# A change to a kernel

A Trainium2 kernel in raw Bass. Each change is traced through the code before it is run; then its result is given, and at the end why.

## The inputs

From the reference program:

~~~python
kernel_name = 'mk_xattn_ffn_d1_seqx_r8_3459d7'
~~~

The reference program's inputs, by name, type and shape:

~~~text
x: float32 [4, 256, 256]
ctx_512: float32 [4, 64, 64]
L0_xattn_Wq: float32 [2048, 256]
L0_xattn_w_kc_q: float32 [16, 128, 192]
L0_xattn_w_kc_kv: float32 [16, 128, 64]
L0_xattn_W_qr: float32 [16, 192, 64]
L0_xattn_W_kr: float32 [16, 64, 64]
L0_xattn_Wo: float32 [256, 2048]
L0_ffn_router_weight: float32 [64, 256]
L0_ffn_e_bias: float32 [64]
L0_ffn_w_gate: float32 [64, 256, 88]
L0_ffn_w_up: float32 [64, 256, 88]
L0_ffn_w_down: float32 [64, 88, 256]
L0_ffn_sh_gate: float32 [256, 88]
L0_ffn_sh_up: float32 [256, 88]
L0_ffn_sh_down: float32 [88, 256]
~~~

## The kernel

This version passes the check below.

~~~python
import concourse.bass as bass
from concourse import mybir
from contextlib import ExitStack
P = 128
BATCH, SEQ, DIM = 4, 256, 256
TOK = BATCH * SEQ
TILES = TOK // P
TPB = SEQ // P
KEYS, DC = 64, 64
HEADS, HK, DQ, RK = 16, 128, 192, 64
PAIRS = HEADS // 2
QC = 2
QP = DQ // QC
CH = DIM // P
EXP, GRP, EPG = 64, 8, 8
TOPG, TOPK, FF = 4, 8, 88
CAP = 128
SCALE = 2.5
EPS = 1e-5
OUTS = 4
WARM = 3
NSUM = 4
TABLE = [m % 4 if m < 48 else m % 3 if m < 60 else m % 2 for m in range(EXP)]
CLOSING = (3, 2, 0, 1)
BIG = 3.0e38
PICKED = 2048.0
FAR = CAP - PICKED
NOROW = 2.0 * EXP * CAP
ROW = DIM + EXP + 4
C_NUM = DIM + EXP
C_IDENT = 0
C_KEY = C_IDENT + P
C_TOK = C_KEY + EXP
C_COS = C_TOK + TILES
C_SIN = C_COS + DC
C_TRI = C_SIN + DC
C_ALL = C_TRI + P
def program(nc, a, out, dbg):
    f32, f16, u32 = mybir.dt.float32, mybir.dt.float16, mybir.dt.uint32
    ALU, ACT, AX = mybir.AluOpType, mybir.ActivationFunctionType, mybir.AxisListType
    ctx = ExitStack()
    with ctx:
        def sb(name, shape, dt=f32):
            return ctx.enter_context(nc.sbuf_tensor(name, shape, dt))
        def sem(name):
            return ctx.enter_context(nc.semaphore(name))
        xe_table = nc.dram_tensor("xe_table", (EXP * CAP, ROW), f32, kind="Internal").ap()
        sums = [nc.dram_tensor(f"sums{s}", (TOK + CAP, DIM), f32, kind="Internal").ap() for s in range(NSUM)]
        const = sb("const", [P, C_ALL])
        x = sb("x", [P, TILES, DIM])
        hn = sb("hn", [P, TILES, ROW])
        hnT = sb("hnT", [P, CH, TOK])
        bd = sb("bd", [P, BATCH, 2, KEYS])
        g_sb = sb("g_sb", [P, CH, BATCH, PAIRS, P])
        v_sb = sb("v_sb", [P, BATCH, PAIRS, DIM])
        region = sb("region", [P, 26624])
        small = sb("small", [P, 2048])
        near16 = sb("near16", [P, P], f16)
        ones16 = sb("ones16", [P, P], f16)
        def view(base, off, *dims):
            n = 1
            for d in dims:
                n *= d
            ap = base[:, off:off + n]
            if len(dims) == 2:
                ap = ap.rearrange("p (a b) -> p a b", b=dims[1])
            if len(dims) == 3:
                ap = ap.rearrange("p (a b c) -> p a b c", b=dims[1], c=dims[2])
            if len(dims) == 4:
                ap = ap.rearrange("p (a b c d) -> p a b c d", b=dims[1], c=dims[2], d=dims[3])
            return ap
        wkcq = view(region, 0, HEADS, QC, HK)
        wqr = view(region, 4096, HEADS, QC, RK)
        wkr = view(region, 6144, PAIRS, 2, DC)
        a_sb = view(region, 8192, PAIRS, HK)
        e_sb = view(region, 10240, HEADS, DC)
        wkv = view(region, 11264, HEADS, DC)
        wq = view(region, 12288, HEADS, DIM)
        wo = view(region, 16384, HEADS, DIM)
        c_sb = view(region, 20480, PAIRS, DIM)
        f_sb = view(region, 22528, PAIRS, DIM)
        ctx_sb = view(region, 24576, 2, DC)
        kvr = view(region, 24704, 2, 2 * DC)
        kvt = view(region, 24960, 2, DC)
        p_sb = view(region, 4864, 2, HEADS * KEYS)
        pt_sb = view(region, 6912, 2, PAIRS, P)
        WG = EPG * CH * 2 * FF
        WD = EPG * DIM
        WSLOTS = 4
        w_at = [12288, 12288 + WG + WD, 0, WG + WD]
        wgu_sb = [view(region, o, EPG, CH, 2 * FF) for o in w_at]
        wdn_sb = [view(region, o + WG, EPG, DIM) for o in w_at]
        h_sh = view(region, 22016, TOK)
        empty = view(region, 26240 - ROW, ROW)
        zeros = view(region, 26240, DIM)
        g_flat = g_sb[:, :, :, :, :].rearrange("p a b c d -> p (a b c d)")
        v_flat = v_sb[:, :, :, :].rearrange("p a b c -> p (a b c)")
        XS = 3
        xe = [view(g_flat, s * GRP * ROW, GRP, ROW) for s in range(XS)]
        xt = [view(v_flat, s * 512, 2, CH, CAP) for s in range(2)]
        sg = [view(v_flat, 1024 + s * 256, 2, FF) for s in range(2)]
        hw = [view(v_flat, 1536 + s * 256, 2, FF) for s in range(2)]
        ht = [view(v_flat, 2048 + s * 256, 2, CAP) for s in range(2)]
        YS = 4
        ysb = [view(v_flat, 2560 + s * 512, 2, DIM) for s in range(YS)]
        sg_sh = view(v_flat, 4608, 512)
        SLOT = GRP * ROW
        acc = [view(g_flat, 2 * SLOT, TILES, DIM), view(g_flat, SLOT, TILES, DIM), view(g_flat, 0, TILES, DIM),
               view(v_flat, 5120, TILES, DIM)]
        at = [0]
        def take(*dims):
            n = 1
            for d in dims:
                n *= d
            v = view(small, at[0], *dims)
            at[0] += n
            return v
        rmax, rsum = take(2, HEADS), take(2, HEADS)
        stats, mv = take(TILES, 6), take(TILES, 2)
        veps, lnv, rs0, rs1, rstd = take(TILES), take(TILES), take(TILES), take(TILES), take(TILES)
        ebias = take(EXP)
        el, sc = take(EXP), take(EXP)
        s0 = take(EXP + 1)
        pair = take(GRP, EPG * (EPG - 1) // 2)
        gsum = take(2 * GRP)
        top4 = take(2 * 8)
        msk = take(EXP)
        rep = take(EXP + 1)
        top8, key8 = take(8), take(TOPK)
        wsum = take(TILES)
        key, keys = take(EXP), take(EXP)
        shw = view(region, 25536, 2 * CH, FF)
        shd = view(region, 24064, DIM)
        rw = view(region, 25216, CH, EXP)
        pick16 = region[:, 24320:24576].bitcast(f16).rearrange("p (t e) -> p t e", e=EXP)
        assert at[0] <= 2048
        rows8 = sb("rows8", [P, TILES * TOPK], u32)
        ident = const[:, C_IDENT:C_IDENT + P]
        bank = [ctx.enter_context(nc.psum_tensor(f"bank{i}", [P, 512], f32)) for i in range(8)]
        names = ("ld_const ld_x ld_ctx ld_wqr0 ld_wqr1 ld_wkr ld_wkcq0 ld_wkcq1 ld_wq0 ld_wq1 ld_wkv ld_wo ld_router ld_sh ld_empty "
                 "wkr_zero filled zeroed ctx_roped bd_zero zero_ok num_ok prep_mm prep_act prep_dve stats1 rstd1 hn1 "
                 "scores nmax expd probs pt pt_sb attn x_ok stats2 rstd2 hn2 "
                 "hn2T hn2T_sb logits elog pick slot_read rows weights spread "
                 "sh_gu sh_act sh_h sh_dn sh_added "
                 "tx xt_ok gu silu h th ht_ok dn y_ok "
                 "added outd d_chain a_chain small_ok").split()
        S = {n: sem(n) for n in names}
        s_w = [sem(f"ld_expert{s}") for s in range(WSLOTS)]
        s_xe = [[sem(f"ld_rows{s}_{pr}") for pr in range(4)] for s in range(XS)]
        s_sum = [sem(f"summed{s}") for s in range(NSUM)]
        s_acc = [[sem(f"ld_sums{s}_{q}") for q in range(OUTS)] for s in range(NSUM)]
        def sums_after(m, s):
            return 16 * TABLE[:max(m, 0)].count(s)
        block = ctx.enter_context(nc.Block())
        TPV = 2 * PAIRS
        items = ([("A", n) for n in range(2)] + [("K", 0)] + [("E", n) for n in range(2)]
                 + [("C", n) for n in range(4)] + [("G", n) for n in range(12)]
                 + [("H", n) for n in range(4)] + [("G", n) for n in range(12, 16)]
                 + [("F", n) for n in range(4)] + [("V", n) for n in range(TPV)])
        NI = len(items)
        NV = NI - 4 - TPV
        bank_of = [n % 8 if n < NV else 4 + (n - NV) % 4 for n in range(NI)]
        by_act = [n < 13 or n % 2 == 0 for n, it in enumerate(items[:NV])]
        by_act += [j % 3 == 0 for j in range(4 + TPV)]
        def out_by(n):
            a = sum(by_act[:n + 1])
            return a, n + 1 - a
        def move_out(eng, kind, j, n, copy, done):
            b = bank[bank_of[n]]
            if kind == "K":
                eng.wait_ge(S["bd_zero"], 1)
                src = b[:, 0:256].rearrange("p (b k) -> p b k", b=BATCH)
                copy(bd[0:DC, :, 0, :], src[0:DC])
                copy(bd[DC:P, :, 1, :], src[DC:P]).then_inc(done, 1)
            if kind == "A":
                copy(a_sb[:, 4 * j:4 * j + 4, :], b[:, :].rearrange("p (a k) -> p a k", a=4)).then_inc(done, 1)
            if kind == "E":
                copy(e_sb[:, 8 * j:8 * j + 8, :], b[:, :].rearrange("p (h d) -> p h d", d=DC)).then_inc(done, 1)
            if kind == "C":
                copy(c_sb[:, 2 * j:2 * j + 2, :], b[:, :].rearrange("p (a m) -> p a m", a=2)).then_inc(done, 1)
            if kind == "F":
                copy(f_sb[:, 2 * j:2 * j + 2, :], b[:, :].rearrange("p (a m) -> p a m", a=2)).then_inc(done, 1)
            if kind == "H":
                copy(hnT[:, :, 2 * j * P:(2 * j + 2) * P],
                     b[:, :].rearrange("p (c m) -> p c m", c=CH)).then_inc(done, 1)
            if kind == "G":
                copy(g_sb[:, j % 2, :, j // 2, :], b[:, :].rearrange("p (b k) -> p b k", b=BATCH)).then_inc(done, 1)
            if kind == "V":
                copy(v_sb[:, 2 * (j % 2):2 * (j % 2) + 2, j // 2, :],
                     b[:, :].rearrange("p (b m) -> p b m", b=2)).then_inc(done, 1)
        @block.sync
        def _(sp):
            for j in range(2):
                hs = slice(8 * j, 8 * j + 8)
                sp.dma_start(wqr[0:QP, hs, :, :], a["wqr"][:, hs, :, :]).then_inc(S[f"ld_wqr{j}"], 16)
                sp.dma_start(wkcq[0:QP, hs, :, :], a["wkcq"][:, hs, :, :]).then_inc(S[f"ld_wkcq{j}"], 16)
                if j == 0:
                    sp.dma_start(ctx_sb[:, :, :], a["ctx"]).then_inc(S["ld_ctx"], 16)
                    sp.dma_start(const[:, :], a["const"]).then_inc(S["ld_const"], 16)
            sp.wait_ge(S["wkr_zero"], 1)
            for h2 in range(2):
                hs = slice(h2 * RK, (h2 + 1) * RK)
                sp.dma_start(wkr[hs, :, h2, :], a["wkr"][hs]).then_inc(S["ld_wkr"], 16)
            for j in range(2):
                hs = slice(8 * j, 8 * j + 8)
                sp.dma_start(wq[:, hs, :], a["wq"][:, hs, :]).then_inc(S[f"ld_wq{j}"], 16)
            sp.dma_start(x[:, :, :], a["x"].rearrange("(t p) m -> p t m", p=P)).then_inc(S["ld_x"], 16)
            sp.dma_start(wkv[:, :, :], a["wkv"]).then_inc(S["ld_wkv"], 16)
            sp.dma_start(wo[:, :, :], a["wo"]).then_inc(S["ld_wo"], 16)
            sp.dma_start(rw[:, :, :], a["rw"]).then_inc(S["ld_router"], 16)
            sp.dma_start(ebias, a["ebias"]).then_inc(S["ld_router"], 16)
            sp.dma_start(shw[:, :, :], a["shw"]).then_inc(S["ld_sh"], 16)
            sp.dma_start(empty, a["empty"]).then_inc(S["ld_empty"], 16)
            sp.wait_ge(S["ld_empty"], 16)
            for i in range(EPG):
                sp.dma_start(xe_table[i * GRP * CAP:(i + 1) * GRP * CAP, :].rearrange("(s g) m -> s g m", g=GRP),
                             empty.unsqueeze(1).to_broadcast([P, GRP, ROW])).then_inc(S["filled"], 16)
            sp.wait_ge(S["zero_ok"], 1)
            for s in range(NSUM):
                sp.dma_start(sums[s].rearrange("(t p) m -> p t m", p=P),
                             zeros.unsqueeze(1).to_broadcast([P, TILES + 1, DIM])).then_inc(S["zeroed"], 16)
            def load_weights(n):
                i, pr = n // 4, n % 4
                s, gs = i % WSLOTS, slice(2 * pr, 2 * pr + 2)
                sp.dma_start(wgu_sb[s][:, gs], a["wgu"][i, :, gs]).then_inc(s_w[s], 16)
                sp.dma_start(wdn_sb[s][0:FF, gs], a["wdn"][i, :, gs]).then_inc(s_w[s], 16)
            def load_rows(n):
                i, pr = n // 4, n % 4
                gs = slice(2 * pr, 2 * pr + 2)
                src = xe_table[i * GRP * CAP:(i + 1) * GRP * CAP, :].rearrange("(s g) m -> s g m", g=GRP)
                sp.dma_start(xe[i % XS][:, gs, :], src[:, gs, :]).then_inc(s_xe[i % XS][pr], 16)
            sp.wait_ge(S["prep_mm"], NI)
            sp.dma_start(shd[0:FF, :], a["shd"]).then_inc(S["ld_sh"], 16)
            for n in range(3 * 4):
                load_weights(n)
            sp.wait_ge(S["attn"], TILES)
            for n in range(3 * 4, 4 * 4):
                load_weights(n)
            sp.wait_ge(S["spread"], 16 * TILES * TOPK)
            for n in range(4 * XS):
                load_rows(n)
            LAG = 3
            for n in range(EXP // 2):
                if n + 4 * WSLOTS < EXP // 2:
                    sp.wait_ge(S["dn"], n + 1)
                    load_weights(n + 4 * WSLOTS)
                m = n - LAG
                if m >= 0 and m + 4 * XS < EXP // 2:
                    for s in range(NSUM):
                        sp.wait_ge(s_sum[s], sums_after(2 * m + 2, s))
                    load_rows(m + 4 * XS)
            for s in CLOSING:
                for r in range(NSUM) if s != CLOSING[0] else ():
                    sp.wait_ge(s_sum[r], sums_after(EXP - EPG, r))
                sp.wait_ge(s_sum[s], sums_after(EXP, s))
                for q in range(OUTS):
                    ts = slice(q * TILES // OUTS, (q + 1) * TILES // OUTS)
                    sp.dma_start(acc[s][:, ts, :],
                                 sums[s][0:TOK, :].rearrange("(t p) m -> p t m", p=P)[:, ts, :]).then_inc(s_acc[s][q], 16)
            for q in range(OUTS):
                ts = slice(q * TILES // OUTS, (q + 1) * TILES // OUTS)
                sp.wait_ge(S["added"], (NSUM - 1) * OUTS + q + 1)
                sp.dma_start(out.rearrange("(t p) m -> p t m", p=P)[:, ts, :], x[:, ts, :]).then_inc(S["outd"], 16)
            sp.wait_ge(S["outd"], 16 * OUTS)
        @block.tensor
        def _(pe):
            mm, tr = nc.tensor.matmul, nc.tensor.transpose
            def settle(n):
                act, dve = out_by(n)
                pe.wait_ge(S["prep_act"], act)
                if dve:
                    pe.wait_ge(S["prep_dve"], dve)
            def scores(t):
                if t >= 2:
                    pe.wait_ge(S["expd"], t - 1)
                for half in range(2):
                    if t == 0:
                        settle(NV - 5 if half == 0 else NV - 1)
                    for c in range(CH):
                        last = mm(bank[2 * (t % 2) + half][:, :], hnT[:, c, t * P:(t + 1) * P],
                                  g_sb[:, c, t // TPB, 4 * half:4 * half + 4, :].rearrange("p a b -> p (a b)"),
                                  start=(c == 0), stop=(c == CH - 1))
                last.then_inc(S["scores"], 1)
            pe.wait_ge(S["bd_zero"], 1)
            for w in range(WARM):
                mm(bank[0][:, :], bd[:, 0].rearrange("p h k -> p (h k)"), bd[:, :, :, :].rearrange("p b h k -> p (b h k)"),
                   start=True, stop=True)
            seen = set()
            for n, (kind, j) in enumerate(items):
                b = bank[bank_of[n]]
                if n == NV:
                    scores(0)
                if n == NV + 8:
                    scores(1)
                if n >= 8:
                    settle(n - 8 if n < NV else max(n - 4, NV - 1))
                first = kind not in seen
                seen.add(kind)
                if kind == "K":
                    pe.wait_ge(S["ctx_roped"], 1)
                    pe.wait_ge(S["ld_const"], 16)
                    for c in range(2):
                        last = tr(b[:, c * P:(c + 1) * P], kvr[:, c, :], ident)
                if kind == "A":
                    pe.wait_ge(S[f"ld_wqr{j}"], 16)
                    pe.wait_ge(S[f"ld_wkcq{j}"], 16)
                    for q in range(4):
                        for c in range(QC):
                            for h2 in range(2):
                                h = 8 * j + 2 * q + h2
                                last = mm(b[h2 * RK:(h2 + 1) * RK, q * HK:(q + 1) * HK], wqr[0:QP, h, c, :],
                                          wkcq[0:QP, h, c, :], start=(c == 0), stop=(c == QC - 1))
                if kind == "E":
                    if first:
                        pe.wait_ge(S["ld_wkr"], 32)
                    settle(items.index(("A", j)))
                    for q in range(4):
                        p = 4 * j + q
                        last = mm(b[:, q * P:(q + 1) * P], a_sb[:, p, :], wkr[:, p, :, :].rearrange("p a d -> p (a d)"),
                                  start=True, stop=True)
                if kind == "C":
                    settle(items.index(("E", j // 2)))
                    pe.wait_ge(S[f"ld_wq{j // 2}"], 16)
                    for q in range(2):
                        for h2 in range(2):
                            h = 4 * j + 2 * q + h2
                            last = mm(b[h2 * DC:(h2 + 1) * DC, q * DIM:(q + 1) * DIM], e_sb[:, h, :], wq[:, h, :],
                                      start=True, stop=True)
                if kind == "F":
                    if first:
                        pe.wait_ge(S["ld_wkv"], 16)
                        pe.wait_ge(S["ld_wo"], 16)
                    for q in range(2):
                        for h2 in range(2):
                            h = 4 * j + 2 * q + h2
                            last = mm(b[h2 * DC:(h2 + 1) * DC, q * DIM:(q + 1) * DIM], wkv[:, h, :], wo[:, h, :],
                                      start=True, stop=True)
                if kind == "H":
                    pe.wait_ge(S["hn1"], 2 * j + 2)
                    for q in range(2):
                        for c in range(CH):
                            o = (c * 2 + q) * P
                            last = tr(b[:, o:o + P], hn[:, 2 * j + q, c * P:(c + 1) * P], ident)
                if kind == "G":
                    p, c = j // 2, j % 2
                    settle(items.index(("C", p // 2)))
                    last = mm(b[:, :], c_sb[:, p, c * P:(c + 1) * P],
                              bd[:, :, :, :].rearrange("p b h k -> p (b h k)"), start=True, stop=True)
                if kind == "V":
                    p, bp = j // 2, j % 2
                    for q in range(2):
                        last = mm(b[:, q * DIM:(q + 1) * DIM],
                                  bd[:, 2 * bp + q, :, :].rearrange("p h k -> p (h k)"),
                                  f_sb[:, p, :], start=True, stop=True)
                last.then_inc(S["prep_mm"], 1)
            def turn_probs(t):
                pe.wait_ge(S["probs"], t + 1)
                if t:
                    pe.wait_ge(S["pt_sb"], 2 * t)
                for half in range(2):
                    if t == 0:
                        settle(NI - 4 + half)
                    for q in range(4):
                        p = 4 * half + q
                        last = tr(bank[4 + half][:, q * P:(q + 1) * P], p_sb[:, t % 2, p * P:(p + 1) * P], ident)
                    last.then_inc(S["pt"], 1)
            def attend(t, half):
                if half == 0 and t:
                    pe.wait_ge(S["x_ok"], t)
                if half == 0 and t >= 3:
                    pe.wait_ge(S["slot_read"], t - 2)
                if t == 0:
                    settle(NI - 1)
                pe.wait_ge(S["pt_sb"], 2 * t + 1 + half)
                for p in range(4 * half, 4 * half + 4):
                    last = mm(bank[6][:, 0:DIM], pt_sb[:, t % 2, p, :], v_sb[:, t // TPB, p, :],
                              start=(p == 0), stop=(p == PAIRS - 1))
                return last
            turned, routed = [0], [0]
            def bank7_read():
                if turned[0]:
                    pe.wait_ge(S["hn2T_sb"], turned[0])
                if routed[0]:
                    pe.wait_ge(S["elog"], routed[0])
            def turn_hn2(t):
                pe.wait_ge(S["hn2"], t + 1)
                bank7_read()
                for c in range(CH):
                    last = tr(bank[7][:, c * P:(c + 1) * P], hn[:, t, c * P:(c + 1) * P], ident)
                last.then_inc(S["hn2T"], 1)
                turned[0] = t + 1
            def route_logits(t):
                bank7_read()
                if t == 0:
                    pe.wait_ge(S["ld_router"], 32)
                for c in range(CH):
                    last = mm(bank[7][:, 256:256 + EXP], hnT[:, c, t * P:(t + 1) * P], rw[:, c, :],
                              start=(c == 0), stop=(c == CH - 1))
                last.then_inc(S["logits"], 1)
                routed[0] = t + 1
            def slot_numbers(t):
                pe.wait_ge(S["pick"], t + 1)
                if t >= TILES - 2:
                    pe.wait_ge(S["slot_read"], t)
                    pe.wait_ge(S["x_ok"], TILES)
                o = bank[6][:, 256:256 + EXP]
                last = mm(o, near16[:, :], pick16[:, t, :], start=True, stop=(t == 0))
                for q in range(t):
                    last = mm(o, ones16[:, :], pick16[:, q, :], start=False, stop=(q == t - 1))
                return last
            def shared_gate_up(half):
                if half == 0:
                    pe.wait_ge(S["ld_sh"], 32)
                    pe.wait_ge(S["expd"], TILES)
                pe.wait_ge(S["hn2T_sb"], 4 * half + 4)
                for gu in range(2):
                    for c in range(CH):
                        last = mm(bank[2 * half + gu][0:FF, :], shw[:, gu * CH + c, :],
                                  hnT[:, c, half * 512:(half + 1) * 512], start=(c == 0), stop=(c == CH - 1))
                last.then_inc(S["sh_gu"], 1)
            for t in range(TILES + 2):
                if t < TILES:
                    turn_probs(t)
                if t + 2 < TILES:
                    scores(t + 2)
                if t < TILES:
                    last = attend(t, 0)
                if t >= TILES:
                    shared_gate_up(t - TILES)
                if 1 <= t <= TILES:
                    turn_hn2(t - 1)
                if t < TILES:
                    last = attend(t, 1)
                if t == TILES:
                    route_logits(t - 1)
                if t >= 2:
                    last = slot_numbers(t - 2)
                last.then_inc(S["attn"], 1)
                if 1 <= t < TILES:
                    route_logits(t - 1)
            for t in range(TILES):
                if t % 4 == 0:
                    pe.wait_ge(S["sh_h"], t // 4 + 1)
                if t == 0:
                    pe.wait_ge(S["pt_sb"], 2 * TILES)
                b = bank[(4, 5, 2, 3)[t // 2]]
                last = mm(b[:, (t % 2) * DIM:(t % 2 + 1) * DIM], h_sh[0:FF, t * P:(t + 1) * P], shd[0:FF, :],
                          start=True, stop=True)
                if t % 2:
                    last.then_inc(S["sh_dn"], 1)
            def turn_rows(n):
                i, pr = n // 4, n % 4
                pe.wait_ge(s_xe[i % XS][pr], 16 * (i // XS + 1))
                if n >= 2:
                    pe.wait_ge(S["xt_ok"], n - 1)
                for q in range(2):
                    for c in range(CH):
                        last = tr(bank[n % 2][:, (q * CH + c) * P:(q * CH + c + 1) * P],
                                  xe[i % XS][:, 2 * pr + q, c * P:(c + 1) * P], ident)
                last.then_inc(S["tx"], 1)
            def gate_up(n):
                i, pr = n // 4, n % 4
                if pr == 0:
                    pe.wait_ge(s_w[i % WSLOTS], 16 * EPG * (i // WSLOTS + 1))
                pe.wait_ge(S["xt_ok"], n + 1)
                if n >= 2:
                    pe.wait_ge(S["h"], n - 1)
                for q in range(2):
                    for c in range(CH):
                        last = mm(bank[2 + n % 2][:, q * 2 * FF:(q + 1) * 2 * FF], xt[n % 2][:, q, c, :],
                                  wgu_sb[i % WSLOTS][:, 2 * pr + q, c, :], start=(c == 0), stop=(c == CH - 1))
                last.then_inc(S["gu"], 1)
            def turn_hidden(n):
                pe.wait_ge(S["h"], n + 1)
                if n >= 2:
                    pe.wait_ge(S["ht_ok"], n - 1)
                for q in range(2):
                    last = tr(bank[4 + n % 2][0:FF, q * CAP:(q + 1) * CAP], hw[n % 2][:, q, :], ident)
                last.then_inc(S["th"], 1)
            def down(n):
                i, pr = n // 4, n % 4
                pe.wait_ge(S["ht_ok"], n + 1)
                if n >= 2:
                    pe.wait_ge(S["y_ok"], n - 1)
                for q in range(2):
                    last = mm(bank[6 + n % 2][:, q * DIM:(q + 1) * DIM], ht[n % 2][0:FF, q, :],
                              wdn_sb[i % WSLOTS][0:FF, 2 * pr + q, :], start=True, stop=True)
                last.then_inc(S["dn"], 1)
            pe.wait_ge(S["sh_added"], TILES // 2)
            pe.wait_ge(S["slot_read"], TILES)
            NP = EXP // 2
            for n in range(NP + 3):
                if n < NP:
                    turn_rows(n)
                if 2 <= n < NP + 2:
                    turn_hidden(n - 2)
                if 1 <= n < NP + 1:
                    gate_up(n - 1)
                if n >= 3:
                    down(n - 3)
        @block.scalar
        def _(act):
            A = nc.scalar.activation
            nc.scalar.preload_act_table_set("natural_log_exp_and_others")
            def copy_out(o, i):
                return A(o, i, ACT.Copy)
            def rsqrt_seed(ts, ready, n, done):
                act.wait_ge(ready, n)
                A(lnv[:, ts], veps[:, ts], ACT.Ln, scale=-2.0).then_inc(S["a_chain"], 1)
                act.wait_ge(S["a_chain"], n)
                A(rs0[:, ts], lnv[:, ts], ACT.Exp, scale=-0.5).then_inc(done, 1)
            def exp_scores(t, h0=0, h1=HEADS):
                if h0 == 0:
                    act.wait_ge(S["nmax"], t + 1)
                    if t >= 2:
                        act.wait_ge(S["pt"], 2 * (t - 1))
                for h in range(h0, h1):
                    last = A(p_sb[:, t % 2, h * KEYS:(h + 1) * KEYS],
                             bank[2 * (t % 2) + h // 8][:, h % 8 * KEYS:(h % 8 + 1) * KEYS], ACT.Exp,
                             bias=rmax[:, t % 2, h:h + 1], accum_out=rsum[:, t % 2, h:h + 1])
                if h1 == HEADS:
                    last.then_inc(S["expd"], 1)
            for n, (kind, j) in enumerate(items):
                if n == 11:
                    rsqrt_seed(slice(0, TILES), S["stats1"], 1, S["rstd1"])
                if by_act[n]:
                    act.wait_ge(S["prep_mm"], n + 1)
                    move_out(act, kind, j, n, copy_out, S["prep_act"])
                if n >= NV and by_act[n]:
                    q = (n - NV) // 3
                    if q < 6:
                        exp_scores(q // 4, 4 * (q % 4), 4 * (q % 4) + 4)
            exp_scores(1, 8)
            for t in range(TILES + 1):
                if t < TILES:
                    for half in range(2):
                        act.wait_ge(S["pt"], 2 * t + half + 1)
                        if t >= 2:
                            act.wait_ge(S["attn"], t - 1)
                        A(pt_sb[:, t % 2, 4 * half:4 * half + 4, :],
                          bank[4 + half][:, :].rearrange("p (a b) -> p a b", b=P), ACT.Copy).then_inc(S["pt_sb"], 1)
                if t >= 1:
                    act.wait_ge(S["stats2"], t)
                    A(lnv[:, t - 1:t], veps[:, t - 1:t], ACT.Ln, scale=-2.0).then_inc(S["a_chain"], 1)
                    act.wait_ge(S["a_chain"], t + 1)
                    A(rs0[:, t - 1:t], lnv[:, t - 1:t], ACT.Exp, scale=-0.5).then_inc(S["rstd2"], 1)
                if t >= 1:
                    act.wait_ge(S["hn2T"], t)
                    act.wait_ge(S["scores"], t)
                    A(hnT[:, :, (t - 1) * P:t * P], bank[7][:, 0:DIM].rearrange("p (c q) -> p c q", c=CH),
                      ACT.Copy).then_inc(S["hn2T_sb"], 1)
                if t + 2 < TILES:
                    exp_scores(t + 2, 0, 8)
                if t >= 1:
                    act.wait_ge(S["logits"], t)
                    if t >= 2:
                        act.wait_ge(S["pick"], t - 1)
                    A(el, bank[7][:, 256:256 + EXP], ACT.Exp, scale=-1.0).then_inc(S["elog"], 1)
                if t + 2 < TILES:
                    exp_scores(t + 2, 8, 16)
            for half in range(2):
                act.wait_ge(S["sh_gu"], half + 1)
                if half:
                    act.wait_ge(S["sh_h"], half)
                A(sg_sh[0:FF, :], bank[2 * half][0:FF, :], ACT.Silu).then_inc(S["sh_act"], 1)
            def rows_out(n):
                act.wait_ge(S["tx"], n + 1)
                if n >= 2:
                    act.wait_ge(S["gu"], n - 1)
                A(xt[n % 2], bank[n % 2][:, :].rearrange("p (q c s) -> p q c s", q=2, c=CH),
                  ACT.Copy).then_inc(S["xt_ok"], 1)
            def hidden_out(n):
                act.wait_ge(S["th"], n + 1)
                if n >= 2:
                    act.wait_ge(S["dn"], n - 1)
                A(ht[n % 2][0:FF], bank[4 + n % 2][0:FF, 0:2 * CAP].rearrange("p (q s) -> p q s", q=2),
                  ACT.Copy).then_inc(S["ht_ok"], 1)
            def silu(n):
                act.wait_ge(S["gu"], n + 1)
                if n >= 2:
                    act.wait_ge(S["h"], n - 1)
                A(sg[n % 2], bank[2 + n % 2][:, 0:4 * FF].rearrange("p (q u f) -> p q u f", q=2, u=2)[:, :, 0, :],
                  ACT.Silu).then_inc(S["silu"], 1)
            NP = EXP // 2
            for n in range(NP + 2):
                if n < NP:
                    rows_out(n)
                if n >= 2:
                    hidden_out(n - 2)
                if 1 <= n < NP + 1:
                    silu(n - 1)
        @block.vector
        def _(dve):
            V = nc.vector
            n_chain = [0]
            def then(ins):
                n_chain[0] += 1
                ins.then_inc(S["d_chain"], 1)
                dve.wait_ge(S["d_chain"], n_chain[0])
            def mark(ins):
                n_chain[0] += 1
                ins.then_inc(S["d_chain"], 1)
                return n_chain[0]
            def after(value):
                dve.wait_ge(S["d_chain"], value)
            V.memset(bd[:, :, :, :], 0.0).then_inc(S["bd_zero"], 1)
            V.memset(wkr, 0.0).then_inc(S["wkr_zero"], 1)
            V.memset(zeros, 0.0).then_inc(S["zero_ok"], 1)
            V.memset(ones16[:, :], 1.0)
            V.memset(hn[:, :, C_NUM:ROW], 0.0)
            V.memset(top4, BIG)
            V.memset(s0[:, EXP:EXP + 1], 1e-20)
            V.memset(rep[:, EXP:EXP + 1], -BIG)
            then(V.memset(gsum, BIG))
            dve.wait_ge(S["ld_ctx"], 16)
            dve.wait_ge(S["ld_const"], 16)
            V.tensor_copy(near16[:, :], const[:, C_TRI:C_TRI + P])
            V.tensor_copy(hn[:, :, C_NUM].bitcast(u32), const[:, C_TOK:C_TOK + TILES])
            cosv, sinv = const[:, C_COS:C_COS + DC], const[:, C_SIN:C_SIN + DC]
            hd = DC // 2
            for c in range(2):
                V.tensor_tensor(kvt[:, c, 0:hd], ctx_sb[:, c, hd:DC], sinv[:, 0:hd], ALU.mult)
                V.tensor_tensor(kvt[:, c, hd:DC], ctx_sb[:, c, 0:hd], sinv[:, hd:DC], ALU.mult)
                then(V.tensor_tensor(kvr[:, c, 0:DC], ctx_sb[:, c, :], cosv, ALU.mult))
                then(V.tensor_tensor(kvr[:, c, 0:DC], kvr[:, c, 0:DC], kvt[:, c, :], ALU.add))
                last = V.tensor_copy(kvr[:, c, DC:2 * DC], kvr[:, c, 0:DC])
            last.then_inc(S["ctx_roped"], 1)
            def ln_stats(t):
                then(V.bn_stats(stats[:, t, :], x[:, t, :]))
                return V.bn_aggr(mv[:, t, :], stats[:, t, :])
            def refine(ts):
                then(V.tensor_tensor(rs1[:, ts], rs0[:, ts], veps[:, ts], ALU.mult))
                then(V.tensor_tensor(rs1[:, ts], rs1[:, ts], rs0[:, ts], ALU.mult))
                then(V.scalar_tensor_tensor(rstd[:, ts], rs1[:, ts], 1.5, rs0[:, ts], ALU.add, ALU.mult))
            dve.wait_ge(S["ld_x"], 16)
            for t in range(TILES):
                last = ln_stats(t)
            then(last)
            V.tensor_scalar(veps, mv[:, :, 1], EPS, -0.5, ALU.add, ALU.mult).then_inc(S["stats1"], 1)
            dve.wait_ge(S["rstd1"], 1)
            refine(slice(0, TILES))
            for t in range(TILES):
                V.tensor_scalar(hn[:, t, 0:DIM], x[:, t, :], mv[:, t, 0:1], rstd[:, t:t + 1],
                                ALU.subtract, ALU.mult).then_inc(S["hn1"], 1)
            def softmax_max(t, half):
                if half == 0:
                    dve.wait_ge(S["scores"], t + 1)
                    if t >= 2:
                        dve.wait_ge(S["expd"], t - 1)
                last = V.tensor_reduce(rmax[:, t % 2, 8 * half:8 * half + 8],
                                       bank[2 * (t % 2) + half][:, :].rearrange("p (h k) -> p h k", h=8),
                                       AX.X, ALU.max, negate=True)
                if half == 1:
                    last.then_inc(S["nmax"], 1)
            heads = p_sb.rearrange("p b (h k) -> p b h k", h=HEADS)
            for n, (kind, j) in enumerate(items):
                if not by_act[n]:
                    dve.wait_ge(S["prep_mm"], n + 1)
                    move_out(dve, kind, j, n, V.tensor_copy, S["prep_dve"])
                if n == NV:
                    softmax_max(0, 0)
                    softmax_max(0, 1)
                if n == NV + 13:
                    dve.wait_ge(S["expd"], 1)
                    then(V.reciprocal(rsum[:, 0, :], rsum[:, 0, :]))
                    V.tensor_tensor(heads[:, 0], heads[:, 0],
                                    rsum[:, 0, :].unsqueeze(2).to_broadcast([P, HEADS, KEYS]),
                                    ALU.mult).then_inc(S["probs"], 1)
                if n == NV + 8:
                    softmax_max(1, 0)
                    softmax_max(1, 1)
            for t in range(TILES + 3):
                at1 = t - 1 if 1 <= t <= TILES else None
                pk = t - 2 if 2 <= t < TILES + 2 else None
                pl = t - 3 if t >= 3 else None
                nm = t + 1 if t + 1 < TILES else None
                mx = t + 2 if t + 2 < TILES else None
                if t:
                    dve.wait_ge(S["attn"], t)
                if pl is not None:
                    num = bank[6][:, 256:256 + EXP]
                    q = mark(V.scalar_tensor_tensor(key, num, -float(GRP), const[:, C_KEY:C_KEY + EXP],
                                                    ALU.mult, ALU.add))
                if at1 is not None:
                    V.tensor_tensor(x[:, at1, :], x[:, at1, :], bank[6][:, 0:DIM], ALU.add).then_inc(S["x_ok"], 1)
                if pl is not None:
                    after(q)
                    V.scalar_tensor_tensor(keys, num, FAR, key, ALU.is_lt, ALU.mult).then_inc(S["slot_read"], 1)
                if at1 is not None:
                    dve.wait_ge(S["x_ok"], at1 + 1)
                    a1 = mark(V.bn_stats(stats[:, at1, :], x[:, at1, :]))
                if pl is not None:
                    dve.wait_ge(S["slot_read"], pl + 1)
                    q = mark(V.max(key8, keys))
                if at1 is not None:
                    after(a1)
                    a1 = mark(V.bn_aggr(mv[:, at1, :], stats[:, at1, :]))
                if pl is not None:
                    after(q)
                    V.tensor_scalar(rows8[:, pl * TOPK:(pl + 1) * TOPK], key8, -1.0, NOROW, ALU.mult, ALU.add
                                    ).then_inc(S["rows"], 1)
                if at1 is not None:
                    after(a1)
                    V.tensor_scalar(veps[:, at1:at1 + 1], mv[:, at1, 1:2], EPS, -0.5, ALU.add, ALU.mult
                                    ).then_inc(S["stats2"], 1)
                if pk is not None:
                    dve.wait_ge(S["elog"], pk + 1)
                    p = mark(V.tensor_scalar_add(s0[:, 0:EXP], el, 1.0))
                if pk is not None:
                    after(p)
                    p = mark(V.reciprocal(s0[:, 0:EXP], s0[:, 0:EXP]))
                if pk is not None:
                    after(p)
                    p = mark(V.tensor_tensor(sc, s0[:, 0:EXP], ebias, ALU.add))
                if pk is not None:
                    after(p)
                    g = sc.rearrange("p (g e) -> p g e", g=GRP)
                    o = 0
                    for d in range(1, EPG):
                        last = V.tensor_tensor(pair[:, :, o:o + EPG - d], g[:, :, 0:EPG - d], g[:, :, d:EPG], ALU.add)
                        o += EPG - d
                    p = mark(last)
                if nm is not None:
                    dve.wait_ge(S["expd"], nm + 1)
                    n = mark(V.reciprocal(rsum[:, nm % 2, :], rsum[:, nm % 2, :]))
                if pk is not None:
                    after(p)
                    p = mark(V.tensor_reduce(gsum[:, 0:GRP], pair, AX.X, ALU.max))
                if nm is not None:
                    after(n)
                    V.tensor_tensor(heads[:, nm % 2], heads[:, nm % 2],
                                    rsum[:, nm % 2, :].unsqueeze(2).to_broadcast([P, HEADS, KEYS]),
                                    ALU.mult).then_inc(S["probs"], 1)
                if at1 is not None:
                    dve.wait_ge(S["rstd2"], at1 + 1)
                    ts = slice(at1, at1 + 1)
                    a1 = mark(V.scalar_tensor_tensor(rs1[:, ts], rs0[:, ts], veps[:, ts], rs0[:, ts],
                                                     ALU.mult, ALU.mult))
                if pk is not None:
                    after(p)
                    p = mark(V.max(top4[:, 0:8], gsum[:, 0:GRP]))
                if at1 is not None:
                    after(a1)
                    a1 = mark(V.scalar_tensor_tensor(rstd[:, ts], rs1[:, ts], 1.5, rs0[:, ts], ALU.add, ALU.mult))
                if pk is not None:
                    after(p)
                    p = mark(V.match_replace(rep[:, 0:2 * GRP], top4.rearrange("p (a b) -> p a b", b=8)[:, :, 0:TOPG],
                                             gsum, -BIG))
                if at1 is not None:
                    after(a1)
                    V.tensor_scalar(hn[:, at1, 0:DIM], x[:, at1, :], mv[:, at1, 0:1], rstd[:, at1:at1 + 1],
                                    ALU.subtract, ALU.mult).then_inc(S["hn2"], 1)
                if pk is not None:
                    after(p)
                    p = mark(V.scalar_tensor_tensor(msk.rearrange("p (g e) -> p g e", g=GRP),
                                                    rep[:, 0:GRP].unsqueeze(2).to_broadcast([P, GRP, EPG]), -BIG, g,
                                                    ALU.is_equal, ALU.mult))
                if mx is not None:
                    softmax_max(mx, 0)
                if pk is not None:
                    after(p)
                    p = mark(V.max(top8, msk))
                if mx is not None:
                    softmax_max(mx, 1)
                if pk is not None:
                    after(p)
                    p = mark(V.match_replace(rep[:, 0:EXP], top8, msk, -BIG))
                if pk is not None:
                    after(p)
                    V.tensor_single_scalar(pick16[:, pk, :], rep[:, 0:EXP], -BIG, ALU.is_equal).then_inc(S["pick"], 1)
                    then(V.scalar_tensor_tensor(s0, rep, -BIG, s0, ALU.is_equal, ALU.mult,
                                                accum_out=wsum[:, pk:pk + 1]))
                    then(V.reciprocal(wsum[:, pk:pk + 1], wsum[:, pk:pk + 1]))
                    V.tensor_scalar(hn[:, pk, DIM:DIM + EXP], s0[:, 0:EXP], wsum[:, pk:pk + 1], SCALE,
                                    ALU.mult, ALU.mult).then_inc(S["weights"], 1)
            for half in range(2):
                dve.wait_ge(S["sh_act"], half + 1)
                V.tensor_tensor(h_sh[0:FF, half * 512:(half + 1) * 512], sg_sh[0:FF, :], bank[2 * half + 1][0:FF, :],
                                ALU.mult).then_inc(S["sh_h"], 1)
            for j in range(TILES // 2):
                dve.wait_ge(S["sh_dn"], j + 1)
                b = bank[(4, 5, 2, 3)[j]]
                V.tensor_tensor(x[:, 2 * j:2 * j + 2, :], x[:, 2 * j:2 * j + 2, :],
                                b[:, :].rearrange("p (t m) -> p t m", t=2), ALU.add).then_inc(S["sh_added"], 1)
            def hidden(n):
                i, pr = n // 4, n % 4
                dve.wait_ge(S["silu"], n + 1)
                if n >= 2:
                    dve.wait_ge(S["th"], n - 1)
                for q in range(2):
                    g = 2 * pr + q
                    last = V.scalar_tensor_tensor(
                        hw[n % 2][:, q, :], sg[n % 2][:, q, :],
                        xe[i % XS][:, g, DIM + GRP * g + i:DIM + GRP * g + i + 1],
                        bank[2 + n % 2][:, (2 * q + 1) * FF:(2 * q + 2) * FF], ALU.mult, ALU.mult)
                last.then_inc(S["h"], 1)
            def y_out(n):
                dve.wait_ge(S["dn"], n + 1)
                for s in range(NSUM):
                    if sums_after(2 * (n - YS + 1), s) > 0:
                        dve.wait_ge(s_sum[s], sums_after(2 * (n - YS + 1), s))
                V.tensor_copy(ysb[n % YS], bank[6 + n % 2][:, :].rearrange("p (q m) -> p q m", q=2)
                              ).then_inc(S["y_ok"], 1)
            def add_sums(k, q):
                s, ts = CLOSING[k], slice(q * TILES // OUTS, (q + 1) * TILES // OUTS)
                dve.wait_ge(s_acc[s][q], 16)
                if k:
                    dve.wait_ge(S["added"], (k - 1) * OUTS + q + 1)
                V.tensor_tensor(x[:, ts, :], x[:, ts, :], acc[s][:, ts, :], ALU.add).then_inc(S["added"], 1)
            NP = EXP // 2
            for n in range(1, NP + 3):
                if n < NP + 1:
                    hidden(n - 1)
                if n >= 3:
                    y_out(n - 3)
                q = n - (NP + 3 - OUTS)
                if q >= 0:
                    add_sums(0, q)
            for k in range(1, NSUM):
                for q in range(OUTS):
                    add_sums(k, q)
        @block.gpsimd
        def _(pool):
            G = nc.gpsimd
            pool.wait_ge(S["filled"], 16 * EPG)
            for t in range(TILES):
                pool.wait_ge(S["rows"], t + 1)
                pool.wait_ge(S["weights"], t + 1)
                for m in range(t * TOPK, (t + 1) * TOPK):
                    G.indirect_dma_start(
                        out=xe_table[:, :], out_offset=bass.IndirectOffsetOnAxis(ap=rows8[:, m:m + 1], axis=0),
                        in_=hn[:, t, :], in_offset=None,
                        bounds_check=EXP * CAP - 1, oob_is_err=False).then_inc(S["spread"], 16)
            pool.wait_ge(S["zeroed"], 16 * NSUM)
            for n in range(EXP // 2):
                i, pr = n // 4, n % 4
                pool.wait_ge(S["y_ok"], n + 1)
                for q in range(2):
                    m = 2 * n + q
                    s = TABLE[m]
                    if sums_after(m, s):
                        pool.wait_ge(s_sum[s], sums_after(m, s))
                    G.indirect_dma_start(
                        out=sums[s][:, :],
                        out_offset=bass.IndirectOffsetOnAxis(
                            ap=xe[i % XS][:, 2 * pr + q, C_NUM:C_NUM + 1].bitcast(u32), axis=0),
                        in_=ysb[n % YS][:, q, :], in_offset=None, compute_op=ALU.add).then_inc(s_sum[s], 16)
def constants():
    import numpy as np
    c = np.zeros((P, C_ALL), np.float32)
    c[:, C_IDENT:C_IDENT + P] = np.eye(P)
    e = np.arange(EXP)
    c[:, C_KEY:C_KEY + EXP] = NOROW - ((e % EPG) * GRP * CAP + e // EPG) - GRP * PICKED
    c[:, C_TOK:C_TOK + TILES] = np.arange(P)[:, None] + P * np.arange(TILES)
    inv = (1.0 / np.float32(10000.0) ** (np.arange(0, DC, 2, dtype=np.float32) / np.float32(DC))).astype(np.float32)
    fr = np.arange(KEYS, dtype=np.float32)[:, None] * inv[None, :]
    cos, sin = np.repeat(np.cos(fr), 2, -1), np.repeat(np.sin(fr), 2, -1)
    sin[:, :DC // 2] *= -1.0
    c[:, C_COS:C_COS + DC] = np.tile(cos, (P // KEYS, 1))
    c[:, C_SIN:C_SIN + DC] = np.tile(sin, (P // KEYS, 1))
    c[:, C_TRI:C_TRI + P] = np.triu(np.ones((P, P)), 1) - PICKED * np.eye(P)
    return c
def empty_row():
    import numpy as np
    r = np.zeros((P, ROW), np.float32)
    r[:, C_NUM] = (TOK + np.arange(P)).astype(np.uint32).view(np.float32)
    return r
def kernel(**inputs):
    import numpy as np
    import concourse.bacc as bacc
    from concourse.bass_utils import run_bass_kernel_spmd
    v = {k.removeprefix("L0_"): np.asarray(a) for k, a in inputs.items()}
    def pack(w):
        e, r, c = w.shape
        return w.reshape(GRP, EPG, r // P, P, c).transpose(1, 3, 0, 2, 4)
    gate, up = pack(v["ffn_w_gate"]), pack(v["ffn_w_up"])
    d = {
        "x": v["x"].reshape(TOK, DIM),
        "ctx": v["ctx_512"].reshape(2, P, DC).transpose(1, 0, 2),
        "const": constants(),
        "empty": empty_row(),
        "wq": v["xattn_Wq"].reshape(HEADS, HK, DIM).transpose(1, 0, 2),
        "wkcq": v["xattn_w_kc_q"].reshape(HEADS, HK, QC, QP).transpose(3, 0, 2, 1),
        "wqr": v["xattn_W_qr"].reshape(HEADS, QC, QP, RK).transpose(2, 0, 1, 3),
        "wkr": v["xattn_W_kr"].reshape(PAIRS, 2, DC, RK).transpose(1, 3, 0, 2).reshape(2 * RK, PAIRS, DC),
        "wkv": v["xattn_w_kc_kv"].transpose(1, 0, 2),
        "wo": v["xattn_Wo"].reshape(DIM, HEADS, HK).transpose(2, 1, 0),
        "rw": v["ffn_router_weight"].reshape(EXP, CH, P).transpose(2, 1, 0),
        "ebias": np.tile(v["ffn_e_bias"].reshape(1, EXP), (P, 1)),
        "shw": np.concatenate([v[n].reshape(CH, P, FF).transpose(1, 0, 2) for n in ("ffn_sh_gate", "ffn_sh_up")], 1),
        "shd": v["ffn_sh_down"],
        "wgu": np.concatenate([gate, up], 4).reshape(EPG, P, GRP, CH, 2 * FF),
        "wdn": v["ffn_w_down"].reshape(GRP, EPG, FF, DIM).transpose(1, 2, 0, 3),
    }
    nc = bacc.Bacc("TRN2", target_bir_lowering=False, num_devices=1)
    arrays, aps = {}, {}
    for name, arr in d.items():
        arr = np.ascontiguousarray(arr)
        arrays[f"in_{name}"] = arr
        aps[name] = nc.dram_tensor(f"in_{name}", arr.shape, mybir.dt.float32, kind="ExternalInput").ap()
    out = nc.dram_tensor("out", (TOK, DIM), mybir.dt.float32, kind="ExternalOutput").ap()
    program(nc, aps, out, None)
    r = run_bass_kernel_spmd(nc, [arrays], core_ids=[0])
    return r.results[0]["out"].reshape(BATCH, SEQ, DIM)
~~~

## The check

Each version is built for the chip and then run in the instruction-level simulator with its race detector on. The run must end, and the outputs must be finite and agree with the reference within bounds. A version can fail by a data race, a semaphore race, a deadlock, NaN or inf, wrong values, a read of memory that it has not written, or a refusal by the build. The simulator fills memory that was never written with NaN and refuses most reads of bytes that still belong to an earlier tile. The race detector takes semaphore waits and drains, with what follows from them, as order. Queue order serves between TensorE's matmuls and transposes, except in the row-tile case below; on another engine it does not order a compute instruction's write after an earlier compute instruction's read, whatever the distance. It also counts as data races, when nothing orders them, two engines on one PSUM bank and 32-partition quadrant, reads included; two matmuls from different row tiles of one tiling mode into one bank and quadrant; and two Pool instructions in which different Q7 cores both read or both write the same 16 partitions, the cores being counted from each operand's start partition. A wait on an engine's compute instruction covers its earlier compute instructions. Most reads of SBUF or PSUM bytes last written under another tensor's name are refused, padding included.

## Change 1, to the kernel above

~~~diff
--- before.py
+++ after.py
@@ -281,10 +281,12 @@
                                   g_sb[:, c, t // TPB, 4 * half:4 * half + 4, :].rearrange("p a b -> p (a b)"),
                                   start=(c == 0), stop=(c == CH - 1))
                 last.then_inc(S["scores"], 1)
+            def warm(count):
+                for w in range(count):
+                    mm(bank[0][:, :], bd[:, 0].rearrange("p h k -> p (h k)"),
+                       bd[:, :, :, :].rearrange("p b h k -> p (b h k)"), start=True, stop=True)
             pe.wait_ge(S["bd_zero"], 1)
-            for w in range(WARM):
-                mm(bank[0][:, :], bd[:, 0].rearrange("p h k -> p (h k)"), bd[:, :, :, :].rearrange("p b h k -> p (b h k)"),
-                   start=True, stop=True)
+            warm(WARM)
             seen = set()
             for n, (kind, j) in enumerate(items):
                 b = bank[bank_of[n]]
@@ -488,6 +490,8 @@
                 last.then_inc(S["dn"], 1)
             pe.wait_ge(S["sh_added"], TILES // 2)
             pe.wait_ge(S["slot_read"], TILES)
+            pe.wait_ge(S["spread"], 16 * (TILES * TOPK - 8))
+            warm(9)
             NP = EXP // 2
             for n in range(NP + 3):
                 if n < NP:
~~~

### Trace

1. The hunks in order.
 - Hunk 1 replaces the inline loop of `WARM` matmuls by `def warm(count)`, which writes `bank[0][:, :]` from `bd`, and calls `warm(WARM)`.
 - Hunk 2, after the tensor queue's waits on `sh_added` and `slot_read`, adds `pe.wait_ge(S["spread"], 16 * (TILES * TOPK - 8))` and `warm(9)` before the expert loop. It touches semaphore `spread`, bank 0 and `bd`. No new buffer, no new increment.

2. Hunk 1. `warm(3)` issues the same three matmuls after `pe.wait_ge(S["bd_zero"], 1)`. `bd[:, 0]` is [128, 2, 64], seen as 128 stationary columns; the moving operand is 4*2*64 = 512 columns; the output is [128, 512] fp32, one whole bank. `WARM` is still defined. Nothing differs from the earlier text.

3. Can `warm(9)` collide in bank 0 with a reader? The last foreign reader of bank 0 before the experts is ScalarE's `A(sg_sh[0:FF, :], bank[2 * half][0:FF, :], ACT.Silu)` at half 0. It increments `sh_act`; VectorE waits `sh_act` 1 and then 2 before its multiplies, and those precede the four `sh_added` increments. TensorE has waited for `sh_added` = `TILES // 2` = 4, so that read is finished. Earlier softmax reads of bank 0 by ScalarE are older instructions than the Silu on the same queue, and VectorE's are older than `sh_added`. The next foreign reader is `rows_out(0)`, which waits `tx` >= 1, raised by `turn_rows(0)` after the warm matmuls in TensorE order. Bank 0 is free of conflict.

4. Does `bd` still hold its own bytes? It is a separate tensor, never aliased by `region`, `g_flat` or `v_flat`. Its writers are the `memset` and item K's two copies, long settled by `settle(...)`, and no one writes it later. The values are finite. The nine results are overwritten: `turn_rows(0)` transposes into columns 0 to 511 of bank 0, q = 0..1 and c = 0..1, four blocks of 128. No value is affected.

5. Can the new wait hang? The Pool loop issues 8 tiles * 8 = 64 scatters, each `.then_inc(S["spread"], 16)`, total 1024. The threshold is 16 * (64 - 8) = 896. Pool needs `filled`, `rows` and `weights`; the last `rows` follows `slot_numbers(7)`, which TensorE issued before this point, and `weights` follows from VectorE without the expert loop. The count reaches 896, so there is no deadlock.

6. Which increments meet 896? At t = 0 Pool waits `rows` 1 and `weights` 1 and issues scatters 0 to 7; at t = 3, scatters 24 to 31; at t = 7, after `rows` 8 and `weights` 8, scatters 56 to 63. Between these, Pool waits for VectorE's semaphores only, never for `spread`. So all 64 scatters may be in flight together on one semaphore.

7. Is there an order among their completions that makes 896 mean "scatters 0 to 55"? The Trainium skill's DMA page says that nothing orders DMAs across the 16 engines, that a later DMA's increments can fill the count of an earlier one, and that each in-flight slot should have its own semaphore. With scatter 20 slow on some engine, the increments of later scatters, those of 56 to 63 among them, can supply the counts that it lacks; 896 of the 1024 counts can be made up in many ways.

8. Does another wait pin it down? `slot_read` 8 precedes `rows` 8 in VectorE order, and VectorE never waits for `spread`, so it does not show that any scatter has landed; it does not prevent the last eight from being in flight either. Pool issues tile 7 as soon as `rows` and `weights` reach 8, which does not depend on TensorE passing 896. Hence increments 56 to 63 are unordered with the new wait. The old consumer, `sp.wait_ge(S["spread"], 16 * TILES * TOPK)`, asks for all 1024, which only one set of increments can give.

9. Do the other shared DMA counts behave like this? `s_w[s]` asks 128 per slot use and the next use is issued only after `dn`, which follows that wait; `s_sum[s]` is waited on before each next scatter to the same table; `ld_wkr`, `ld_router`, `ld_sh`, `zeroed` and `filled` are asked for in full. The new wait is the only partial one on unordered DMAs.

10. Weighing: data, banks and progress all hold, and the warm matmuls do not use the scattered rows, so the values would be right. The fault is the wait at 896 of 1024 that different scatters' increments can satisfy, and the check counts it even though nothing is read on its strength. The forecast is a semaphore race on `spread`.

Verdict before the run: it fails with a semaphore race (chance of passing: 10 in 100).

### Result

The version failed with a semaphore race.

~~~text
SemaphoreRace: PE (I-938) waits for semaphore $147 spread >= 896, which can be met by Pool (I-3177) (incremented it to 16), Pool (I-3180) (incremented it to 32), Pool (I-3183) (incremented it to 48), Pool (I-3186) (incremented it to 64), Pool (I-3189) (incremented it to 80), Pool (I-3192) (incremented it to 96), Pool (I-3195) (incremented it to 112), Pool (I-3198) (incremented it to 128), Pool (I-3203) (incremented it to 144), Pool (I-3206) (incremented it to 160), Pool (I-3209) (incremented it to 176), Pool (I-3212) (incremented it to 192), Pool (I-3215) (incremented it to 208), Pool (I-3218) (incremented it to 224), Pool (I-3221) (incremented it to 240), Pool (I-3224) (incremented it to 256), Pool (I-3229) (incremented it to 272), Pool (I-3232) (incremented it to 288), Pool (I-3235) (incremented it to 304), Pool (I-3238) (incremented it to 320), Pool (I-3241) (incremented it to 336), P
~~~

## Trying a fix

Steps 6 to 8 found it: the message's PE wait for `spread` >= 896 needs only 56 of 64 unordered scatters. The printed list, cut after the increment to 336, names Pool scatters. A repair can demand all 1024 counts; the sync queue already does, so `warm(9)` can share the window of `load_rows`.

~~~diff
--- before.py
+++ after.py
@@ -491,5 +491,5 @@
             pe.wait_ge(S["sh_added"], TILES // 2)
             pe.wait_ge(S["slot_read"], TILES)
-            pe.wait_ge(S["spread"], 16 * (TILES * TOPK - 8))
+            pe.wait_ge(S["spread"], 16 * TILES * TOPK)
             warm(9)
             NP = EXP // 2
~~~

The count 16 * 8 * 8 = 1024 is everything that Pool ever adds to `spread`, so one set of increments alone can meet the wait. Pool's scatters need `filled`, `rows` and `weights`, none of which depends on the expert loop, so no deadlock follows. `warm(9)` still precedes `turn_rows(0)`, with bank 0 free and `bd` settled. The remaining risk is a second fault in bank 0 that the first one hid, which the trace makes unlikely. Chance of passing: 96 in 100.

The patched version passed the check.

The run confirms that the full count of 1024 ends the race and that the wait does not deadlock; the patched version was not run on a chip. The patch cures the fault for the check. It gives up the start of `warm(9)` before the last eight scatters have landed. Their own semaphore, with the sync queue waiting on both, would keep that start (not run).

## Why change 1 failed

For a wait like this one, for at least a count of equal DMA increments of which the waiting engine knows none complete, an increment that it did not count is safe only when it is ordered after the wait or after the increments that it counted. The check applies this rule, and scatters 56 to 63 have neither order. Before the change the one wait on `spread` asked for the full sum, which left no increment uncounted.

By the code a chip's values would not suffer: `warm(9)` reads only `bd`, its bank 0 output is overwritten, and the rows are loaded after the full 1024. Only the warm-up's timing would vary (not run).

On a chip. Only the checker objects to this; by the code and the pages no harm to the result on a chip follows (not run).

The trace in hindsight. The forecast was right, by the true cause, and steps 6 to 8 decided it. Recounted, 64 * 16 = 1024 and 56 * 16 = 896 hold, as do step 9's 128 per weight slot (eight DMAs of 16) and the full counts of `ld_wkr`, `ld_router`, `ld_sh`, `zeroed` and `filled`. The patched version keeps `warm(9)` on bank 0 and passes, which agrees with steps 3 and 4, and its wait for all 1024 is the form that step 8 held safe. No step rested on left-out lines.

To carry over. When a wait is added on a semaphore that many DMAs in flight share, compare its threshold with the sum of all increments that can be outstanding; anything less than the full sum can be met by different subsets unless something else, such as other waits, orders them.
